# A change to a kernel

A Trainium2 kernel in raw Bass. Each change is traced through the code before it is run; then its result is given, and at the end why.

## The inputs

The reference program's inputs, by name, type and shape:

~~~text
x: float32 [4, 256, 256]
ctx_512: float32 [4, 256, 64]
g_xattn: float32 [2]
g_ffn: float32 [2]
L0_xattn_W_k: float32 [64, 64]
L0_xattn_b_k: float32 [64]
L0_xattn_ln_gamma: float32 [256]
L0_xattn_ln_beta: float32 [256]
L0_ffn_gate_w: float32 [32, 256]
L0_ffn_Wg: float32 [32, 256, 96]
L0_ffn_Wu: float32 [32, 256, 96]
L0_ffn_Wd: float32 [32, 96, 256]
L0_ffn_cWg: float32 [16, 256, 128]
L0_ffn_cWu: float32 [16, 256, 128]
L0_ffn_cWd: float32 [16, 128, 256]
L1_ffn_Wr: float32 [32, 256]
L1_ffn_br: float32 [32]
L1_ffn_W1: float32 [32, 128, 256]
L1_ffn_W2: float32 [32, 256, 128]
L1_ffn_Ws1: float32 [256, 256]
L1_ffn_Ws2: float32 [256, 256]
~~~

## The kernel

This version passes the check below. Parts that the changes do not touch are left out, as marked.

~~~python
from contextlib import ExitStack
import numpy as np
import concourse.bass as bass
from concourse import mybir
ALU = mybir.AluOpType
ACT = mybir.ActivationFunctionType
AX = mybir.AxisListType
F32 = mybir.dt.float32
F32R = mybir.dt.float32r
P = 128
NB = 4
S = 256
T = NB * S
NT = T // P
HALF = 512
D = 256
KC = D // P
CD = 64
HD = 8
KV = CD // HD
G = D // HD // KV
NH = KV * G
E = 32
TOP0, TOP1, GROUPS, GTOP = 4, 6, 8, 4
INTER0, CHUNKS0 = 96, 16
SMALL_SCALE = 0.05
ROUTE_SCALE = 2.5
NC0 = E * INTER0 // P + CHUNKS0
NC1 = D // P + E
W0 = 3 * D
W1 = 2 * D
SHARED = D // P
SEG = 32
NSEG = NC0 * P // SEG
GW = E + CHUNKS0
SENT = 3.0e38
TAKEN = -3.0e38
LN_EPS = 1e-5
SIM_EPS = 1e-6
SIM_SCALE = 1.0 / 16.0
QH = 8
WH = 4
VW = 2 * HD + 1
OW = HD + 1
WIN = VW * (WH - 1)
SCORE_SCALE = HD ** -0.5
def build(nc, x_d, ctx_d, ctxT_d, wkT_d, rows_d, router_d, ident_d, select_d, fold_d, w0_d, w1_d, out_d, cw0_d, cw1_d):
    with ExitStack() as ctx:
        def sb(name, shape, dt=F32):
            return ctx.enter_context(nc.sbuf_tensor(name, shape, dt))
        def sem(name):
            return ctx.enter_context(nc.semaphore(name))
        psum = ctx.enter_context(nc.psum_tensor("psum", [P, 8, 512], F32))
        bank = [psum[:, i, :] for i in range(8)]
        with ExitStack() as scope:
            def early(name, shape, dt=F32):
                return scope.enter_context(nc.sbuf_tensor(name, shape, dt))
            ctxT = early("ctxT", [CD + 1, T])
            ctx_tok = early("ctx_tok", [P, NT, KV, HD])
            kv = early("kv", [P, NT, CD])
            kvT = early("kvT", [CD, T])
            xnT = early("xnT", [P, NB, KC, S])
            outT = early("outT", [CD, NB, S])
        qS = sb("qS", [P, KV, T], F32R)
        with ExitStack() as scope:
            vw_all = scope.enter_context(nc.sbuf_tensor("vw_all", [P, 2, 2, KV, 2 * WIN + VW], F32R))
            vw_hi = scope.enter_context(nc.sbuf_tensor("vw_hi", [P, 2, 2, KV, 2 * WIN + VW], F32R))
            oq = scope.enter_context(nc.sbuf_tensor("oq", [WH * VW, 2, 2, S], F32))
        w_hi = sb("w_hi", [P, 2, W0], F32R)
        w_lo = sb("w_lo", [P, 2, W0], F32R)
        cwB = sb("cwB", [P, 2, T])
        nonlin = sb("nonlin", [P, 2, HALF])
        product = sb("product", [P, 2, HALF])
        act_hi = sb("act_hi", [P, 2, HALF], F32R)
        act_lo = sb("act_lo", [P, 2, HALF], F32R)
        w_raw = sb("w_raw", [P, 2, W0])
        ident = sb("ident", [P, P])
        select = sb("select", [GW, 2, P])
        wkT = sb("wkT", [CD + 1, CD])
        ctx_hi = sb("ctx_hi", [P, NT, KV, HD], F32R)
        ctx_lo = sb("ctx_lo", [P, NT, KV, HD], F32R)
        rows = sb("rows", [P, 2 * D + E + 4])
        gamma, beta = rows[:, 0:D], rows[:, D:2 * D]
        router_bias = rows[:, 2 * D:2 * D + E]
        fold = sb("fold", [WH * VW, WH * OW])
        router = sb("router", [P, 2, KC, E])
        router_hi = sb("router_hi", [P, 2, KC, E], F32R)
        router_lo = sb("router_lo", [P, 2, KC, E], F32R)
        tanh_g = sb("tanh_g", [P, 4])
        half_pow = sb("half_pow", [P, NT])
        x = sb("x", [P, NT, D])
        xn = sb("xn", [P, NT, D])
        xT_hi = sb("xT_hi", [P, KC, T], F32R)
        xT_lo = sb("xT_lo", [P, KC, T], F32R)
        bn = sb("bn", [P, NT, 6])
        mv = sb("mv", [P, NT, 2])
        var = sb("var", [P, NT])
        rstd = sb("rstd", [P, NT])
        neg_max = sb("neg_max", [P, NT])
        exp_sum = sb("exp_sum", [P, NT])
        coef = sb("coef", [P, NT])
        neg_mr = sb("neg_mr", [P, NT])
        logit = sb("logit", [P, NT, E + 4])
        mark = sb("mark", [P, NT, E + 4])
        top8 = sb("top8", [P, NT, 8])
        take = sb("take", [P, NT, 8])
        score = sb("score", [P, NT, E])
        chosen = sb("chosen", [P, NT, E])
        pair = sb("pair", [P, 6, NT * GROUPS])
        gsum = sb("gsum", [P, NT, GROUPS + 4])
        gmark = sb("gmark", [P, NT, GROUPS + 4])
        gtake = sb("gtake", [P, NT, 8])
        wsum = sb("wsum", [P, NT])
        cw = sb("cw", [P, NT, GW])
        cwT = sb("cwT", [GW, T])
        k_tok = sb("k_tok", [P, 2, KV, G, 32])
        q_tok = k_tok
        kS = sb("kS", [P, KV, T], F32R)
        row_max = sb("row_max", [P, NT, KV, G])
        neg_mT = sb("neg_mT", [QH, 2, S], F32R)
        ex = sb("ex", [P, 2, 4, S])
        with ExitStack() as scope:
            k_late = scope.enter_context(nc.sbuf_tensor("k_late", [P, NT // 2, KV, G, 32], F32))
        ex_hi = sb("ex_hi", [P, 3, 4, S], F32R)
        ex_lo = sb("ex_lo", [P, 3, 4, S], F32R)
        def keys(n):
            return k_tok[:, n % 2] if n < NT // 2 else k_late[:, n - NT // 2]
        o_rec = sb("o_rec", [P, 2, QH])
        o_tok = sb("o_tok", [P, 2, QH, HD])
        ctx_in, ctxtok_in, ident_in, rows_in = sem("ctx_in"), sem("ctxtok_in"), sem("ident_in"), sem("rows_in")
        select_in = sem("select_in")
        x_in = [sem("x_in0"), sem("x_in1")]
        w_in = [[sem("w0_in0"), sem("w0_in1")], [sem("w1_in0"), sem("w1_in1")]]
        mrow_in = sem("mrow_in")
        out_done = sem("out_done")
        chain = sem("chain")
        pool_chain = sem("pool_chain")
        ctx_split = sem("ctx_split")
        router_split = sem("router_split")
        consts_set = sem("consts_set")
        vw_set = sem("vw_set")
        tanh_done = sem("tanh_done")
        kv_ready, kv_saved = sem("kv_ready"), sem("kv_saved")
        ktok_ready, kT_ready, kT_saved = sem("ktok_ready"), sem("kT_ready"), sem("kT_saved")
        var_ready, rstd_ready, xn_ready = sem("var_ready"), sem("rstd_ready"), sem("xn_ready")
        xnT_ready, xnT_saved = sem("xnT_ready"), sem("xnT_saved")
        outT_ready, outT_saved = sem("outT_ready"), sem("outT_saved")
        sim_ready, simvar_ready, simr_ready = sem("sim_ready"), sem("simvar_ready"), sem("simr_ready")
        z_ready, e_ready = sem("z_ready"), sem("e_ready")
        xT_ready, xhi_ready, xlo_ready = sem("xT_ready"), sem("xhi_ready"), sem("xlo_ready")
# ... lines 151 to 160 left out
        def two(name):
            return [sem(name + "0"), sem(name + "1")]
# ... lines 163 to 170 left out
        st_ready, exp_done, av_step = sem("st_ready"), sem("exp_done"), sem("av_step")
        oq_saved, ot_ready, ot_read, o_added = sem("oq_saved"), sem("ot_ready"), sem("ot_read"), sem("o_added")
        x_done = [sem("x_done_A"), sem("x_done_B"), sem("x_done_D")]
        NCH = [NC0, NC1]
        WCOL = [W0, W1]
        XBANK = [[0, 1, 4, 2], [0, 1, 6, 7]]
        LTBANK = [(3, 7), (0, 1)]
        CWB = [(5, 7), (3, 2)]
        CWU = [(4, 6), (3, 2)]
        DONE0 = [0, 2 * SHARED]
        STEPS = 16
        NSTEP = NB * STEPS
        STATS_AT, APPLY_AT = {0: 1}, {1: 1}
        SPLIT_AT = {1: 2, 3: 3}
        QFLIP_AT = {2: 4, 3: 5, 5: 6, 7: 7}
        for nb in range(2, NB):
            at = (nb - 2) * STEPS
            STATS_AT[at + 6], APPLY_AT[at + 8] = nb, nb
            SPLIT_AT[at + 13], SPLIT_AT[at + 17] = 2 * nb, 2 * nb + 1
            for k in range(4):
                QFLIP_AT[at + (15, 17, 19, 21)[k]] = 4 * nb + k
        def ex_dve(step):
            return 2 if step == NSTEP - 1 else 1
        QBANK = (4, 3, 4, 3)
        D_STATS, D_APPLY, D_FLIP, D_LOGITS, D_STATS2, D_APPLY2, D_ROUTE = 4, 6, 8, 9, 9, 11, 10
        block = ctx.enter_context(nc.Block())
        @block.sync
        def _(sp):
            sp.dma_start(ctxT[:], ctxT_d).then_inc(ctx_in, 16)
            sp.dma_start(wkT[:], wkT_d).then_inc(ctx_in, 16)
            xt = x_d.rearrange("b (s p) d -> p (b s) d", p=P)
            sp.dma_start(x[:, 4:8], xt[:, 4:8]).then_inc(x_in[1], 16)
            sp.dma_start(rows[:], rows_d).then_inc(rows_in, 16)
            sp.dma_start(router[:], router_d).then_inc(rows_in, 16)
            sp.dma_start(select[:], select_d).then_inc(select_in, 16)
            sp.dma_start(fold[:], fold_d).then_inc(select_in, 16)
            def load(stage, c, slot):
                src = (w0_d, w1_d)[stage]
                sp.dma_start(w_raw[:, slot, 0:WCOL[stage]], src[c]).then_inc(w_in[stage][slot], 16)
            def load_cw(stage, c, slot):
                if stage == 0:
                    for s in range(P // SEG):
                        row = cw0_d[bass.ds(c * (P // SEG) + s, 1), :]
                        sp.dma_start(cwB[s * SEG:(s + 1) * SEG, slot, :],
                                     row.broadcast_to([SEG, T])).then_inc(cw_in[0][slot], 16)
                else:
                    row = cw1_d[bass.ds(c - SHARED, 1), :]
                    sp.dma_start(cwB[:, slot, :], row.broadcast_to([P, T])).then_inc(cw_in[1][slot], 16)
            def first_loads(stage):
                for slot in range(2):
                    if stage:
                        sp.wait_ge(wlo_done[0], NC0 - 1 + 2 * slot)
                    load(stage, slot, slot)
            def other_loads(stage, first):
                with sp.Fori(first, NCH[stage] // 2) as i:
                    for slot in range(2):
                        sp.wait_ge(wlo_done[stage], 2 * i + (slot - 1))
                        load(stage, 2 * i + slot, slot)
                        sp.wait_ge(gated_done[stage], 4 * i + (2 * slot - 2) - DONE0[stage])
                        load_cw(stage, 2 * i + slot, slot)
            first_loads(0)
            sp.wait_ge(cw_written[0], 64)
            load_cw(0, 1, 1)
            other_loads(0, 1)
            first_loads(1)
            for mq in range(4 * NB):
                b, q = mq // 4, mq % 4
                sp.wait_ge(mT_saved, mq + 1)
                for g in range(G):
                    sp.dma_start(qS[32 * g + 24:32 * g + 25, 2 * q:2 * q + 2, b * S:(b + 1) * S].bitcast(F32),
                                 neg_mT[g:QH:G, mq % 2, :].bitcast(F32)).then_inc(mrow_in, 16)
            for c in (2, 3):
                sp.wait_ge(wlo_done[1], c - 1)
                load(1, c, c % 2)
            sp.wait_ge(cw_written[1], 32)
            load_cw(1, 3, 1)
            other_loads(1, 2)
            ot = out_d.rearrange("b (s p) d -> p (b s) d", p=P)
            for q in range(4):
                sp.wait_ge(x_done[2], q + 1)
                sp.dma_start(ot[:, 2 * q:2 * q + 2], x[:, 2 * q:2 * q + 2]).then_inc(out_done, 16)
            sp.wait_ge(out_done, 64)
        @block.gpsimd
        def _(pool):
            pool.memset(half_pow[:], -0.5).then_inc(pool_chain, 1)
            pool.wait_ge(pool_chain, 1)
            def ln_rstd(group, tiles):
                pool.wait_ge(var_ready, group + 1)
                a, b = tiles[0], tiles[-1] + 1
                pool.tensor_tensor(rstd[:, a:b], var[:, a:b], half_pow[:, 0:b - a], ALU.pow).then_inc(rstd_ready, 1)
            def w_low(stage, c, slot, a=0, b=None):
                b = b or WCOL[stage]
                pool.wait_ge(whi_done[stage], c + 1)
                pool.tensor_tensor(w_lo[:, slot, a:b], w_raw[:, slot, a:b],
                                   w_hi[:, slot, a:b].bitcast(F32), ALU.subtract).then_inc(wlo_done[stage], 1)
            for h in range(2):
                ln_rstd(h, range(4 * h, 4 * h + 4))
            def sim_rstd(b):
                pool.wait_ge(simvar_ready, b + 1)
                pool.tensor_tensor(rstd[:, 2 * b:2 * b + 2], var[:, 2 * b:2 * b + 2],
                                   half_pow[:, 0:2], ALU.pow).then_inc(simr_ready, 1)
# ... lines 272 to 292 left out
            for vw in (vw_all, vw_hi):
                pool.memset(vw[:, :, :, :, WIN + HD:WIN + HD + 1].bitcast(F32), 1.0).then_inc(vw_set, 1)
            def values(b):
                if b >= 2:
                    pool.wait_ge(av_step, STEPS * (b - 1))
                for tc in range(2):
                    for vw, part, at in ((vw_all, ctx_hi, WIN), (vw_all, ctx_lo, WIN + HD + 1), (vw_hi, ctx_hi, WIN)):
                        pool.tensor_copy(vw[:, b % 2, tc, :, at:at + HD],
                                         part[:, 2 * b + tc].bitcast(F32)).then_inc(vw_set, 1)
# ... lines 302 to 318 left out
            def shared_low(blk):
                pool.wait_ge(acthi_done[1], blk + 1)
                if blk >= 2:
                    pool.wait_ge(down_done[1], blk - 1)
                pool.tensor_tensor(act_lo[:, blk % 2], nonlin[:, blk % 2], act_hi[:, blk % 2].bitcast(F32),
                                   ALU.subtract).then_inc(actlo_done[1], 1)
# ... lines 325 to 337 left out
        def _(sc):
            xt = x_d.rearrange("b (s p) d -> p (b s) d", p=P)
            sc.dma_start(x[:, 0:4], xt[:, 0:4]).then_inc(x_in[0], 16)
            sc.dma_start(ctx_tok[:], ctx_d.rearrange("b (s p) (j d) -> p (b s) j d", p=P, d=HD)).then_inc(ctxtok_in, 16)
            sc.dma_start(ident[:], ident_d).then_inc(ident_in, 16)
            def k_split(n):
                if n == 0:
                    sc.wait_ge(ctx_split, 2)
                    sc.wait_ge(consts_set, 2)
                if n >= NT // 2:
                    sc.wait_ge(late_set, 2)
                elif n >= 2:
                    sc.wait_ge(kT_ready, 2 * (n - 1))
                for part, src in ((0, ctx_hi), (1, ctx_hi), (2, ctx_lo)):
                    sc.activation(keys(n)[:, :, :, 8 * part:8 * part + 8],
                                  src[:, n].bitcast(F32).unsqueeze(2).broadcast_to([P, KV, G, HD]),
                                  ACT.Copy).then_inc(ktok_ready, 1)
            def k_save(n):
                for jh in range(2):
                    sc.wait_ge(kT_ready, 2 * n + jh + 1)
                    sc.activation(kS[:, 4 * jh:4 * jh + 4, n * P:(n + 1) * P],
                                  bank[(5 if n < NT // 2 else 6) + jh].rearrange("p (j t) -> p j t", j=4), ACT.Copy).then_inc(kT_saved, 1)
            sc.wait_ge(rows_in, 32)
            sc.activation(tanh_g[:], rows[:, 2 * D + E:2 * D + E + 4], ACT.Tanh).then_inc(tanh_done, 1)
            def kv_save(h):
                sc.wait_ge(kv_ready, 2 * h + 1)
                sc.activation(kvT[:, h * HALF:(h + 1) * HALF], bank[h][0:CD, :], ACT.Copy).then_inc(kv_saved, 1)
                sc.wait_ge(kv_ready, 2 * h + 2)
                sc.activation(kv[:, 4 * h:4 * h + 4].rearrange("p n c -> p (n c)"), bank[(2, 5)[h]][:, 0:4 * CD],
                              ACT.Copy).then_inc(kv_saved, 1)
            def xnT_save(b):
                sc.wait_ge(xnT_ready, b + 1)
                sc.activation(xnT[:, b].rearrange("p k s -> p (k s)"), bank[3 + b % 2],
                              ACT.Copy).then_inc(xnT_saved, 1)
            kv_save(0)
            xnT_save(0)
            for b in range(NB):
# ... lines 375 to 378 left out
                if b + 1 < NB:
                    xnT_save(b + 1)
            def w_high(stage, c, slot, a=0, b=None):
                b = b or WCOL[stage]
                sc.wait_ge(w_in[stage][slot], 8 * (c - slot) + 16)
                sc.activation(w_hi[:, slot, a:b], w_raw[:, slot, a:b], ACT.Copy).then_inc(whi_done[stage], 1)
            def x_high(stage, h):
                for k in range(KC):
                    u = 2 * h + k
                    sc.wait_ge(xT_ready, 4 * stage + u + 1)
                    sc.activation(xT_hi[:, k, h * HALF:(h + 1) * HALF], bank[XBANK[stage][u]], ACT.Copy).then_inc(xhi_ready, 1)
            def save_logits(stage, h):
                sc.wait_ge(lgT_ready, 2 * stage + h + 1)
                sc.activation(cwT[0:E, h * HALF:(h + 1) * HALF], bank[LTBANK[stage][h]][0:E, :],
                              ACT.Copy).then_inc(lgT_saved, 1)
            def silu(c, h, first=False):
                blk = 2 * c + h
                sc.wait_ge(gate_ready[0], blk + 1)
                if not first:
                    sc.wait_ge(act_done[0], blk - 1)
                sc.activation(nonlin[:, h], bank[2 * h], ACT.Silu).then_inc(nonlin_done[0], 1)
            def next_high(stage, c, slot, first=False):
                if not first:
                    sc.wait_ge(down_done[stage], 2 * c)
                w_high(stage, c + 1, 1 - slot)
            def experts(stage):
                def one(c, slot, last=False):
                    if stage == 0:
                        silu(c, 0)
                    if not last:
                        next_high(stage, c, slot)
                    if stage == 0:
                        silu(c, 1)
# ... lines 412 to 433 left out
            def save_cw(stage, h):
# ... lines 435 to 439 left out
                if stage:
                    sc.dma_start(cw1_d[:, half], cwT[0:E, half]).then_inc(cw_written[1], 16)
                    return
                big = INTER0 // SEG
                small = P // SEG
                sc.dma_start(cw0_d[0:E * big, half].rearrange("(e r) t -> e r t", r=big),
                             cwT[0:E, half].unsqueeze(1).broadcast_to([E, big, HALF])).then_inc(cw_written[0], 16)
                sc.dma_start(cw0_d[E * big:NSEG, half].rearrange("(e r) t -> e r t", r=small),
                             cwT[E:GW, half].unsqueeze(1).broadcast_to([CHUNKS0, small, HALF]))\
                    .then_inc(cw_written[0], 16)
            def save_spread(stage, h):
                sc.wait_ge(cwu_ready, 2 * stage + h + 1)
                sc.activation(cwB[:, 0, h * HALF:(h + 1) * HALF], bank[CWU[stage][h]], ACT.Copy).then_inc(cwu_saved, 1)
            def route_exp(group):
                sc.wait_ge(lmax_ready, group + 1)
                part = score[:] if group == 0 else score[:, 4 * group - 4:4 * group]
                sc.activation(part, part, ACT.Exp, scale=-1.0 if group else 1.0).then_inc(lexp_ready, 1)
            def exponentials(b):
                sc.wait_ge(z_ready, b + 1)
                for n in (2 * b, 2 * b + 1):
                    sc.activation(xn[:, n], xn[:, n], ACT.Exp, bias=neg_max[:, n:n + 1],
                                  accum_out=exp_sum[:, n:n + 1]).then_inc(e_ready, 1)
            def norm(b):
                sc.wait_ge(mr_ready, b + 1)
                for n in (2 * b, 2 * b + 1):
                    sc.activation(xn[:, n], x[:, n], ACT.Identity, bias=neg_mr[:, n:n + 1],
                                  scale=rstd[:, n:n + 1]).then_inc(xn_ready, 1)
# ... lines 467 to 495 left out
            def q_save(u):
                n, jh = u // 2, u % 2
                sc.wait_ge(qT_ready, u + 1)
                src = bank[QBANK[u] if u < 4 else 3]
                sc.activation(qS[:, 4 * jh:4 * jh + 4, n * P:(n + 1) * P],
                              src.rearrange("p (j t) -> p j t", j=4), ACT.Copy).then_inc(qT_saved, 1)
            def save_oq(qi):
                sc.wait_ge(av_step, 4 * (qi + 1))
                if qi >= 2:
                    sc.wait_ge(ot_ready, qi - 1)
                sc.activation(oq[:, qi % 2].rearrange("r g s -> r (g s)"), bank[6 + qi % 2][0:WH * VW, :], ACT.Copy).then_inc(oq_saved, 1)
            sc.activation(coef[:, 0:1], half_pow[:, 0:1], ACT.Exp).then_inc(exp_loaded, 1)
            def shared(blk):
                h = blk % 2
                sc.wait_ge(gate_ready[1], blk + 1)
                if blk >= 2:
                    sc.wait_ge(actlo_done[1], blk - 1)
                sc.activation(nonlin[:, h], bank[h], ACT.Relu).then_inc(relu_done, 1)
                sc.wait_ge(relu_done, blk + 1)
                sc.activation(nonlin[:, h], nonlin[:, h], ACT.Square).then_inc(square_done, 1)
                sc.wait_ge(square_done, blk + 1)
                if blk >= 2:
                    sc.wait_ge(down_done[1], blk - 1)
                sc.activation(act_hi[:, h], nonlin[:, h], ACT.Copy).then_inc(acthi_done[1], 1)
# ... lines 520 to 563 left out
        def _(pe):
            def flip(out, src, inc=None):
                n = src.shape[0]
                ins = pe.transpose(out, src, ident[0:n, 0:n])
                if inc is not None:
                    ins.then_inc(inc, 1)
            def kv_mm(h):
                pe.matmul(bank[h][0:CD, :], wkT[:], ctxT[:, h * HALF:(h + 1) * HALF],
                          start=True, stop=True).then_inc(kv_ready, 1)
                for n in range(4 * h, 4 * h + 4):
                    last = pe.matmul(bank[(2, 5)[h]][:, n % 4 * CD:(n % 4 + 1) * CD], ctxT[:, n * P:(n + 1) * P],
                                     wkT[:], start=True, stop=True)
                last.then_inc(kv_ready, 1)
# ... lines 577 to 579 left out
            def k_flip(n):
                pe.wait_ge(ktok_ready, 3 * (n + 1))
                for jh in range(2):
                    if n:
                        pe.wait_ge(kT_saved, 2 * n + jh - 1)
                    for jj in range(4):
                        src = keys(n)[:, 4 * jh + jj].rearrange("p g c -> p (g c)")
                        flip(bank[(5 if n < NT // 2 else 6) + jh][:, jj * P:(jj + 1) * P], src, kT_ready if jj == 3 else None)
            def xn_flip(b):
                pe.wait_ge(xn_ready, 2 * b + 2)
                if b >= 2:
                    pe.wait_ge(xnT_saved, b - 1)
                for k in range(KC):
                    for st in range(2):
                        u = 2 * k + st
                        flip(bank[3 + b % 2][:, u * P:(u + 1) * P], xn[:, 2 * b + st, k * P:(k + 1) * P],
                             xnT_ready if u == 3 else None)
            def out_mm(b):
                pe.wait_ge(xnT_saved, b + 1)
                pe.wait_ge(kv_saved, 2 if b < 2 else 4)
                if b:
                    pe.wait_ge(outT_saved, b)
                for k in range(KC):
                    last = pe.matmul(bank[7][0:CD, 0:S], kv[:, 2 * b + k], xnT[:, b, k],
                                     start=(k == 0), stop=(k == KC - 1))
                last.then_inc(outT_ready, 1)
            def sim_mm(b):
                pe.wait_ge(outT_saved, b + 1)
                if b == 1:
                    pe.wait_ge(kv_saved, 4)
                for st in range(2):
                    last = pe.matmul(bank[b][:, st * S:(st + 1) * S], outT[:, b, st * P:(st + 1) * P],
                                     kvT[:, b * S:(b + 1) * S], start=True, stop=True)
                last.then_inc(sim_ready, 1)
# ... lines 614 to 623 left out
            def x_flip(stage, h):
                if stage and h == 0:
                    pe.wait_ge(max_done, 32 * NB)
                for k in range(KC):
                    u = 2 * h + k
                    pe.wait_ge(xn_ready, (2 * stage + 1) * NT + 4 * h + 4)
                    for tt in range(4):
                        flip(bank[XBANK[stage][u]][:, tt * P:(tt + 1) * P], xn[:, 4 * h + tt, k * P:(k + 1) * P],
                             xT_ready if tt == 3 else None)
            def logits(stage, h):
                pe.wait_ge(router_split, 2)
                pe.wait_ge(xlo_ready, 4 * stage + 2 * h + 2)
                m = 0
                for rp, xp in ((router_hi, xT_hi), (router_lo, xT_hi), (router_hi, xT_lo)):
                    for k in range(KC):
                        last = pe.matmul(bank[LTBANK[stage][h]][0:E, :], rp[:, stage, k, :],
                                         xp[:, k, h * HALF:(h + 1) * HALF], start=(m == 0), stop=(m == 5))
                        m += 1
                last.then_inc(lgT_ready, 1)
            def logits_flip(stage, h):
                pe.wait_ge(lgT_saved, 2 * stage + h + 1)
                if stage:
                    pe.wait_ge(lmax_ready, 1 + h)
                for n in range(4 * h, 4 * h + 4):
                    flip(bank[2][:, n * E:(n + 1) * E], cwT[0:E, n * P:(n + 1) * P],
                         logits_ready if n % 4 == 3 else None)
            def experts(stage):
                def inner(out, col, slot, h, done):
                    m = 0
                    for wp, xp in ((w_hi, xT_hi), (w_hi, xT_lo), (w_lo, xT_hi)):
                        for k in range(KC):
                            last = pe.matmul(out, wp[:, slot, col + k * P:col + (k + 1) * P],
                                             xp[:, k, h * HALF:(h + 1) * HALF], start=(m == 0), stop=(m == 5))
                            m += 1
                    last.then_inc(done[stage], 1)
                def flip_cw(hh):
                    pe.wait_ge(cw_ready, (1, 2 + hh)[stage])
                    for tt in range(4):
                        flip(bank[CWB[stage][hh]][0:GW, tt * P:(tt + 1) * P], cw[:, 4 * hh + tt],
                             cwT_ready if tt == 3 else None)
                def spread_cw(hh):
                    if hh == 0:
                        pe.wait_ge(select_in, 32)
                    pe.wait_ge(cwT_saved, 2 * stage + hh + 1)
                    pe.matmul(bank[CWU[stage][hh]], select[:, stage, :], cwT[:, hh * HALF:(hh + 1) * HALF],
                              start=True, stop=True).then_inc(cwu_ready, 1)
                def down(blk, slot, h, first=False, final=False, p=None):
                    p = h if p is None else p
                    pe.wait_ge(acthi_done[stage], blk + 1)
                    for m, (ap, wp) in enumerate(((act_hi, w_hi), (act_hi, w_lo), (act_lo, w_hi))):
                        if m == 2:
                            pe.wait_ge(actlo_done[stage], blk + 1)
                        for tt in range(4):
                            n = 4 * h + tt
                            last = pe.matmul(bank[4 + n // 2][:, (n % 2) * D:(n % 2 + 1) * D],
                                             ap[:, p, tt * P:(tt + 1) * P], wp[:, slot, 0:D],
                                             start=first and n % 2 == 0 and m == 0, stop=final and m == 2,
                                             skip_group_check=True)
                    last.then_inc(down_done[stage], 1)
                def block_in(c, slot, h, first, shared_before=False):
                    blk = 2 * c + h
                    if h == 0:
                        pe.wait_ge(whi_done[stage], c + 1)
                        pe.wait_ge(wlo_done[stage], c + 1)
                    banks_free(blk, first, shared_before)
                    products_in(slot, h, h)
                def banks_free(blk, first=False, shared_before=False):
                    if first:
                        return
                    if stage == 0:
                        pe.wait_ge(nonlin_done[0], blk - 1)
                        pe.wait_ge(gated_done[0], blk - 1)
                    elif shared_before:
                        pe.wait_ge(relu_done, blk - 1)
                    else:
                        pe.wait_ge(act_done[1], blk - 1 - DONE0[1])
                def products_in(slot, h, p):
                    if stage:
                        inner(bank[p], D, slot, h, gate_ready)
                    else:
                        inner(bank[2 * p], D, slot, h, gate_ready)
                        inner(bank[2 * p + 1], 2 * D, slot, h, up_ready)
                def chunk(c, slot):
                    for h in range(2):
                        block_in(c, slot, h, False)
                        down(2 * c + h - 1, slot if h else 1 - slot, 1 - h)
                if stage == 0:
                    block_in(0, 0, 0, True)
# ... lines 712 to 722 left out
                    down(2, 1, 0)
                else:
                    block_in(0, 0, 0, True)
                    x_flip(1, 1)
# ... lines 727 to 743 left out
                    chunk(3, 1)
                with pe.Fori(2 if stage else 1, NCH[stage] // 2 - (1 - stage)) as i:
                    chunk(2 * i, 0)
                    chunk(2 * i + 1, 1)
# ... lines 748 to 772 left out
            def bank3_free():
                pe.wait_ge(qT_saved, flips["q"])
                if flips["m"]:
                    pe.wait_ge(mT_saved, flips["m"])
                if flips["o"]:
                    pe.wait_ge(ot_read, flips["o"])
            def q_flip(u):
                n, jh = u // 2, u % 2
                pe.wait_ge(qtok_ready, 3 * (n + 1))
                if u >= 4:
                    bank3_free()
                elif u >= 2:
                    pe.wait_ge(qT_saved, u - 1)
                for jj in range(4):
                    src = q_tok[:, n % 2, 4 * jh + jj].rearrange("p g c -> p (g c)")
                    to = bank[QBANK[u] if u < 4 else 3]
                    flip(to[:, jj * P:(jj + 1) * P], src, qT_ready if jj == 3 else None)
                flips["q"] += 1
            def s_mm(gs):
                b, jp, st, g = gs // 32, gs // 8 % 4, gs // 4 % 2, gs % 4
                pe.wait_ge(qT_saved, 2 * (2 * b + st + 1))
                if gs >= 3:
                    pe.wait_ge(max_done, gs - 2)
                for jj in range(2):
                    j = 2 * jp + jj
                    last = pe.matmul(bank[gs % 3][:, jj * S:(jj + 1) * S],
                                     qS[32 * g:32 * g + 32, j, (2 * b + st) * P:(2 * b + st + 1) * P],
                                     kS[32 * g:32 * g + 32, j, b * S:(b + 1) * S], start=True, stop=True)
                last.then_inc(s_ready, 1)
            def max_flip(mq):
                b, q = mq // 4, mq % 4
                pe.wait_ge(max_done, 8 * (mq + 1))
                bank3_free()
                for st in range(2):
                    flip(bank[3][0:QH, st * P:(st + 1) * P],
                         row_max[:, 2 * b + st, 2 * q:2 * q + 2].rearrange("p j g -> p (j g)"),
                         mT_ready if st == 1 else None)
                flips["m"] += 1
            def st_mm(step):
                b, q, gp, tc = step // STEPS, step // 4 % 4, step // 2 % 2, step % 2
                if step % 4 == 0:
                    pe.wait_ge(mrow_in, 64 * (step // 4 + 1))
                if step:
                    pe.wait_ge(exp_done, step)
                for jj in range(2):
                    for gi in range(2):
                        g, j = 2 * gp + gi, 2 * q + jj
                        last = pe.matmul(bank[4 + gi][:, jj * S:(jj + 1) * S],
                                         kS[32 * g:32 * g + 32, j, b * S + tc * P:b * S + (tc + 1) * P],
                                         qS[32 * g:32 * g + 32, j, b * S:(b + 1) * S], start=True, stop=True)
                last.then_inc(st_ready, 1)
            def av_mm(step):
                b, q, gp, tc = step // STEPS, step // 4 % 4, step // 2 % 2, step % 2
                qi = step // 4
                pe.wait_ge(exlo_done, step + 1)
                pe.wait_ge(exlo2_done, step + 1)
                if step == 0:
                    pe.wait_ge(kT_saved, 2 * NT)
                if step % STEPS == 0:
                    pe.wait_ge(vw_set, 6 * b + 8)
                if step % 4 == 0 and qi >= 2:
                    pe.wait_ge(oq_saved, qi - 1)
                m = 0
                for gi in range(2):
                    for jj in range(2):
                        at = WIN - VW * (2 * jj + gi)
                        for vp, ep in ((vw_all, ex_hi), (vw_hi, ex_lo)):
                            last = pe.matmul(bank[6 + qi % 2][0:WH * VW, gp * S:(gp + 1) * S],
                                             vp[:, b % 2, tc, 2 * q + jj, at:at + WH * VW],
                                             ep[:, step % 3, 2 * gi + jj, :],
                                             start=(tc == 0 and m == 0), stop=(tc == 1 and m == 7))
                            m += 1
                last.then_inc(av_step, 1)
            def o_flip(qi):
                pe.wait_ge(oq_saved, qi + 1)
                bank3_free()
                for st in range(2):
                    to = bank[3][:, st * OW * QH:(st + 1) * OW * QH]\
                        .rearrange("p (j g r) -> p g j r", j=2, g=2)
                    for gp in range(2):
                        last = pe.matmul(to[:, gp], oq[:, qi % 2, gp, st * P:(st + 1) * P],
                                         fold[:].rearrange("r (j c) -> r j c", j=2), start=True, stop=True)
                last.then_inc(ot_ready, 1)
                flips["o"] += 1
            for u in range(4):
                q_flip(u)
            for gs in range(8):
                s_mm(gs)
                if gs == 1:
                    pe.wait_ge(x_done[1], 4)
                if gs in (1, 4):
                    k_flip(NT // 2 + gs // 3)
            max_flip(0)
            for gs in range(8, 14):
                s_mm(gs)
                if gs in (8, 10):
                    k_flip(NT // 2 + gs // 2 - 2)
            st_mm(0)
            for gs in range(14, 16):
                s_mm(gs)
            for step in range(NSTEP):
                b, k = step // STEPS, step % STEPS
                if step:
                    st_mm(step)
# ... lines 877 to 882 left out
                if step in QFLIP_AT:
                    q_flip(QFLIP_AT[step])
                if step % 4 == 0 and step // 4 + 1 < 4 * NB:
                    max_flip(step // 4 + 1)
                if step % 4 == 2 and step > 4:
                    o_flip(step // 4 - 1)
                if b == NB - 1 and k == D_FLIP:
                    x_flip(1, 0)
                if b == NB - 1 and k == D_LOGITS:
                    logits(1, 0)
                if b == NB - 1 and k == D_ROUTE:
                    logits_flip(1, 0)
            av_mm(NSTEP - 2)
# ... lines 896 to 899 left out
        def _(ve):
            steps = [0]
            def step(ins):
                ins.then_inc(chain, 1)
                steps[0] += 1
            def settled():
                ve.wait_ge(chain, steps[0])
            def over(ap, shape):
                return ap.broadcast_to(shape)
            ve.memset(k_tok[:, :, :, :, 24:32], 0.0).then_inc(consts_set, 1)
            ve.wait_ge(consts_set, 1)
            ve.memset(k_tok[:, :, :, :, 24:25], 1.0).then_inc(consts_set, 1)
            def ln_stats(tiles, negative=False):
                for n in tiles:
                    step(ve.bn_stats(bn[:, n], x[:, n]))
                settled()
                for n in tiles:
                    step(ve.bn_aggr(mv[:, n], bn[:, n]))
                settled()
                a, b = tiles[0], tiles[-1] + 1
                if negative:
                    step(ve.tensor_scalar(neg_mr[:, a:b], mv[:, a:b, 0], -1.0, None, ALU.mult))
                ve.tensor_scalar_add(var[:, a:b], mv[:, a:b, 1], LN_EPS).then_inc(var_ready, 1)
            def ln_apply(group, tiles):
                ve.wait_ge(rstd_ready, group + 1)
                for n in tiles:
                    ve.tensor_scalar(xn[:, n], x[:, n], mv[:, n, 0:1], rstd[:, n:n + 1],
                                     ALU.subtract, ALU.mult).then_inc(xn_ready, 1)
            def pair_of(b):
                return (2 * b, 2 * b + 1)
# ... lines 930 to 933 left out
            def sim_stats(b):
                ve.wait_ge(sim_ready, b + 1)
                for st in range(2):
                    step(ve.bn_stats(bn[:, 2 * b + st], bank[b][:, st * S:(st + 1) * S]))
                settled()
                for st in range(2):
                    step(ve.bn_aggr(mv[:, 2 * b + st], bn[:, 2 * b + st]))
                settled()
                ve.tensor_scalar_add(var[:, 2 * b:2 * b + 2], mv[:, 2 * b:2 * b + 2, 1],
                                     SIM_EPS / SIM_SCALE ** 2).then_inc(simvar_ready, 1)
# ... lines 944 to 956 left out
            def sim_add(b):
                ve.wait_ge(e_ready, 2 * b + 2)
                ve.wait_ge(tanh_done, 1)
                step(ve.reciprocal(coef[:, 2 * b:2 * b + 2], exp_sum[:, 2 * b:2 * b + 2]))
                settled()
                step(ve.tensor_scalar(coef[:, 2 * b:2 * b + 2], coef[:, 2 * b:2 * b + 2], tanh_g[:, 0:1], None, ALU.mult))
                settled()
                for n in (2 * b, 2 * b + 1):
                    ve.scalar_tensor_tensor(x[:, n], xn[:, n], coef[:, n:n + 1], x[:, n],
                                            ALU.mult, ALU.add).then_inc(x_done[0], 1)
            def x_low(stage, h):
                for k in range(KC):
                    u = 2 * h + k
                    ve.wait_ge(xhi_ready, 4 * stage + u + 1)
                    ve.tensor_tensor(xT_lo[:, k, h * HALF:(h + 1) * HALF], bank[XBANK[stage][u]],
                                     xT_hi[:, k, h * HALF:(h + 1) * HALF].bitcast(F32), ALU.subtract).then_inc(xlo_ready, 1)
# ... lines 973 to 1000 left out
            def choose(values, taken, width, top, taker, out, a, b):
                for n in range(a, b):
                    step(ve.max(top8[:, n], values[:, n, 0:width]))
                settled()
                step(ve.tensor_copy(taker[:, a:b, 0:top], top8[:, a:b, 0:top]))
                settled()
                for n in range(a, b):
                    step(ve.match_replace(taken[:, n], taker[:, n], values[:, n], TAKEN))
                settled()
                step(ve.tensor_tensor(out[:, a:b], taken[:, a:b, 0:width], values[:, a:b, 0:width], ALU.not_equal))
                settled()
# ... lines 1012 to 1031 left out
            def route_softmax():
# ... lines 1033 to 1044 left out
                settled()
                ve.tensor_scalar(small, small, SMALL_SCALE, None, ALU.mult).then_inc(cw_ready, 1)
            def route_sigmoid(h, part):
                a, b = 4 * h, 4 * h + 4
                s, n4 = score[:, a:b], 4 * GROUPS
                in_group = pair[:, 0].rearrange("p (n g) -> p n g", g=GROUPS)
                if part == 0:
                    ve.wait_ge(logits_ready, 3 + h)
                    ve.tensor_tensor(s, bank[2][:, a * E:b * E].rearrange("p (n e) -> p n e", e=E),
                                     over(router_bias.unsqueeze(1), [P, b - a, E]), ALU.add).then_inc(lmax_ready, 1)
                if part == 1:
                    ve.wait_ge(lexp_ready, 2 + h)
# ... lines 1057 to 1087 left out
            def add_y(stage, q):
                n = 2 * NCH[stage]
                ve.wait_ge(down_done[stage], n if q // 2 else (n - 2, n - 1)[stage])
                xq = x[:, 2 * q:2 * q + 2].rearrange("p n d -> p (n d)")
                ve.scalar_tensor_tensor(xq, bank[4 + q], tanh_g[:, 2 + stage:3 + stage], xq,
                                        ALU.mult, ALU.add).then_inc(x_done[1 + stage], 1)
            def experts(stage):
                def block_act(c, slot, h, first=False, weights="loaded", blk=None, p=None):
                    if blk is None:
                        blk, p = 2 * c + h, h
                    gated, act = product[:, 0], product[:, 1]
                    w = cwB[:, slot, h * HALF:(h + 1) * HALF]
                    if weights == "loaded":
                        if stage == 0:
                            ve.wait_ge(cw_in[0][slot], 32 * (c + slot))
                        else:
                            ve.wait_ge(cw_in[1][slot], 8 * (c + (slot - 2)))
                    elif weights == "selected":
                        ve.wait_ge(cwu_saved, 2 * stage + h + 1)
                    if stage == 0:
# ... lines 1108 to 1111 left out
                        ve.tensor_tensor(act, gated, nonlin[:, p], ALU.mult).then_inc(act_done[0], 1)
                    else:
                        ve.wait_ge(gate_ready[1], blk + 1)
                        ve.scalar_tensor_tensor(gated, bank[p], 0.0, w, ALU.max, ALU.mult).then_inc(gated_done[1], 1)
# ... lines 1116 to 1124 left out
                if stage == 0:
# ... lines 1126 to 1131 left out
                    ve.memset(k_late[:, :, :, :, 24:25], 1.0).then_inc(late_set, 1)
                else:
                    x_low(1, 1)
                    for part in range(5):
# ... lines 1136 to 1139 left out
                    for h in range(2):
                        block_act(3, 1, h)
                with ve.Fori(2 if stage else 1, NCH[stage] // 2 - (1 - stage)) as i:
                    for slot in range(2):
                        for h in range(2):
# ... lines 1145 to 1156 left out
            def q_split(n):
                q8 = xn[:, n].rearrange("p (j g d) -> p j g d", g=G, d=HD)
                buf = q_tok[:, n % 2]
                ve.wait_ge(xn_ready, 2 * NT + n + 1)
                if n >= 2:
                    ve.wait_ge(qT_ready, 2 * (n - 1))
                ve.tensor_copy(buf[:, :, :, 0:8].bitcast(F32R), q8).then_inc(qtok_ready, 1)
                ve.wait_ge(qtok_ready, 3 * n + 1)
                ve.tensor_tensor(buf[:, :, :, 8:16], q8, buf[:, :, :, 0:8], ALU.subtract).then_inc(qtok_ready, 1)
                ve.tensor_copy(buf[:, :, :, 16:24], buf[:, :, :, 0:8]).then_inc(qtok_ready, 1)
            def unit_max(gs):
                b, jp, st, g = gs // 32, gs // 8 % 4, gs // 4 % 2, gs % 4
                ve.wait_ge(s_ready, gs + 1)
                ve.tensor_reduce(row_max[:, 2 * b + st, 2 * jp:2 * jp + 2, g],
                                 bank[gs % 3].rearrange("p (j t) -> p j t", j=2), AX.X, ALU.max).then_inc(max_done, 1)
            def save_max(mq):
                ve.wait_ge(mT_ready, mq + 1)
                if mq >= 2:
                    ve.wait_ge(mrow_in, 64 * (mq - 1))
                ve.tensor_scalar(neg_mT[:, mq % 2], bank[3][0:QH, 0:S], -1.0, None, ALU.mult).then_inc(mT_saved, 1)
            def add_o(qi):
                b, q = qi // 4, qi % 4
                ve.wait_ge(ot_ready, qi + 1)
                ot = bank[3][:, 0:2 * QH * OW].rearrange("p (s i c) -> p s i c", s=2, c=OW)
                step(ve.reciprocal(o_rec[:], ot[:, :, :, HD]))
                settled()
                ve.tensor_tensor(o_tok[:], ot[:, :, :, 0:HD], over(o_rec[:].unsqueeze(3), [P, 2, QH, HD]),
                                 ALU.mult).then_inc(ot_read, 1)
                ve.wait_ge(ot_read, qi + 1)
                xs = x[:, 2 * b:2 * b + 2, q * QH * HD:(q + 1) * QH * HD]
                ve.scalar_tensor_tensor(xs, o_tok[:].rearrange("p s i d -> p s (i d)"), tanh_g[:, 1:2], xs,
                                        ALU.mult, ALU.add).then_inc(o_added, 1)
            ln_apply(6, pair_of(0))
            q_split(0)
            q_split(1)
            for q in range(1, 4):
                add_y(0, q)
            for gs in range(8):
                unit_max(gs)
            save_max(0)
            for gs in range(8, 16):
                unit_max(gs)
            for st in range(NSTEP):
                b, k = st // STEPS, st % STEPS
                ahead = 8 * (st // 4 + 2) + 2 * (st % 4)
                if ahead < 32 * NB:
                    unit_max(ahead)
                    unit_max(ahead + 1)
                ve.wait_ge(exhi_done, st + 1)
                if st >= 3:
                    ve.wait_ge(av_step, st - 2)
                ve.tensor_tensor(ex_lo[:, st % 3, 0:ex_dve(st)], ex[:, st % 2, 0:ex_dve(st)],
                                 ex_hi[:, st % 3, 0:ex_dve(st)].bitcast(F32), ALU.subtract).then_inc(exlo_done, 1)
                if st % 4 == 0 and st // 4 + 1 < 4 * NB:
                    save_max(st // 4 + 1)
                if st % 4 == 2 and st > 4:
                    add_o(st // 4 - 1)
                if st in STATS_AT:
# ... lines 1215 to 1244 left out
def _layouts(v):
    f = np.float32
    def split_rows(w):
        return w.reshape(KC, P, -1).transpose(1, 0, 2)
    def inner_first(w):
        return w.transpose(1, 0, 2).reshape(D, -1)
    def chunks(up, n):
        return up.reshape(KC, P, n, P).transpose(2, 1, 0, 3).reshape(n, P, KC * P)
    gate = np.concatenate([inner_first(v["L0_ffn_Wg"]), inner_first(v["L0_ffn_cWg"])], 1)
    up = np.concatenate([inner_first(v["L0_ffn_Wu"]), inner_first(v["L0_ffn_cWu"])], 1)
    down = np.concatenate([v["L0_ffn_Wd"].reshape(-1, D), v["L0_ffn_cWd"].reshape(-1, D)], 0)
    w0 = np.concatenate([down.reshape(NC0, P, D), chunks(gate, NC0), chunks(up, NC0)], 2)
    up1 = np.concatenate([v["L1_ffn_Ws1"], v["L1_ffn_W1"].reshape(-1, D)], 0).T
    down1 = np.concatenate([v["L1_ffn_Ws2"].T, v["L1_ffn_W2"].transpose(0, 2, 1).reshape(-1, D)], 0)
    w1 = np.concatenate([down1.reshape(NC1, P, D), chunks(up1, NC1)], 2)
    ctx = v["ctx_512"].reshape(T, CD)
    row = np.concatenate([v["L0_xattn_ln_gamma"], v["L0_xattn_ln_beta"], v["L1_ffn_br"], v["g_xattn"], v["g_ffn"]])
    router = np.stack([split_rows(v["L0_ffn_gate_w"].T), split_rows(v["L1_ffn_Wr"].T)], 1)
    select = np.zeros((GW, 2, P), f)
    select[np.arange(P) // INTER0, 0, np.arange(P)] = 1.0
    select[0, 1] = 1.0
    fold = np.zeros((WH, VW, WH, OW), f)
    for i in range(WH):
        fold[i, 0:OW, i, 0:OW] = np.eye(OW)
        fold[i, OW:VW, i, 0:HD] = np.eye(HD)
    fold = fold.reshape(WH * VW, WH * OW)
    return {
        "x": v["x"],
        "ctx": v["ctx_512"],
        "ctxT": np.concatenate([ctx.T, np.ones((1, T), f)], 0),
        "wkT": np.concatenate([v["L0_xattn_W_k"].T, v["L0_xattn_b_k"][None]], 0),
        "rows": np.broadcast_to(row, (P, row.size)),
        "router": router,
        "ident": np.eye(P, dtype=f),
        "select": select,
        "fold": fold,
        "w0": w0,
        "w1": w1,
    }
def kernel(**inputs):
    import concourse.bacc as bacc
    from concourse.bass_utils import run_bass_kernel_spmd
    laid = _layouts({k: np.asarray(a) for k, a in inputs.items()})
    nc = bacc.Bacc("TRN2", target_bir_lowering=False, num_devices=1)
    arrays, args = {}, []
    for name, a in laid.items():
        a = np.ascontiguousarray(a)
        arrays[f"in_{name}"] = a
        args.append(nc.dram_tensor(f"in_{name}", a.shape, mybir.dt.from_np(a.dtype), kind="ExternalInput").ap())
    args.append(nc.dram_tensor("out_x", (NB, S, D), F32, kind="ExternalOutput").ap())
    args.append(nc.dram_tensor("cw0_scratch", (NSEG, T), F32).ap())
    args.append(nc.dram_tensor("cw1_scratch", (E, T), F32).ap())
    build(nc, *args)
    r = run_bass_kernel_spmd(nc, [arrays], core_ids=[0])
    return r.results[0]["out_x"]
~~~

## The check

Each version is built for the chip and then run in the instruction-level simulator with its race detector on. The run must end, and the outputs must be finite and agree with the reference within bounds. A version can fail by a data race, a semaphore race, a deadlock, NaN or inf, wrong values, a read of memory that it has not written, or a refusal by the build. The simulator fills memory that was never written with NaN and refuses most reads of bytes that still belong to an earlier tile. The race detector takes semaphore waits and drains, with what follows from them, as order. Queue order serves between TensorE's matmuls and transposes, except in the row-tile case below; on another engine it does not order a compute instruction's write after an earlier compute instruction's read, whatever the distance. It also counts as data races, when nothing orders them, two engines on one PSUM bank and 32-partition quadrant, reads included; two matmuls from different row tiles of one tiling mode into one bank and quadrant; and two Pool instructions in which different Q7 cores both read or both write the same 16 partitions, the cores being counted from each operand's start partition. A wait on an engine's compute instruction covers its earlier compute instructions. Most reads of SBUF or PSUM bytes last written under another tensor's name are refused, padding included.

## Change 1, to the kernel above

~~~diff
--- before.py
+++ after.py
@@ -40,11 +40,11 @@
 SIM_SCALE = 1.0 / 16.0
 QH = 8
 WH = 4
-VW = 2 * HD + 1
 OW = HD + 1
+VW = 2 * OW
 WIN = VW * (WH - 1)
 SCORE_SCALE = HD ** -0.5
-def build(nc, x_d, ctx_d, ctxT_d, wkT_d, rows_d, router_d, ident_d, select_d, fold_d, w0_d, w1_d, out_d, cw0_d, cw1_d):
+def build(nc, x_d, ctx_d, ctxT_d, wkT_d, rows_d, router_d, ident_d, select_d, w0_d, w1_d, out_d, cw0_d, cw1_d):
     with ExitStack() as ctx:
         def sb(name, shape, dt=F32):
             return ctx.enter_context(nc.sbuf_tensor(name, shape, dt))
@@ -66,6 +66,9 @@
             vw_all = scope.enter_context(nc.sbuf_tensor("vw_all", [P, 2, 2, KV, 2 * WIN + VW], F32R))
             vw_hi = scope.enter_context(nc.sbuf_tensor("vw_hi", [P, 2, 2, KV, 2 * WIN + VW], F32R))
             oq = scope.enter_context(nc.sbuf_tensor("oq", [WH * VW, 2, 2, S], F32))
+            o_rec = scope.enter_context(nc.sbuf_tensor("o_rec", [P, 2 * QH], F32))
+            o_tok = scope.enter_context(nc.sbuf_tensor("o_tok", [P, 2 * QH, 2, HD], F32))
+            o_sum = scope.enter_context(nc.sbuf_tensor("o_sum", [P, 2 * QH, HD], F32))
         w_hi = sb("w_hi", [P, 2, W0], F32R)
         w_lo = sb("w_lo", [P, 2, W0], F32R)
         cwB = sb("cwB", [P, 2, T])
@@ -82,7 +85,6 @@
         rows = sb("rows", [P, 2 * D + E + 4])
         gamma, beta = rows[:, 0:D], rows[:, D:2 * D]
         router_bias = rows[:, 2 * D:2 * D + E]
-        fold = sb("fold", [WH * VW, WH * OW])
         router = sb("router", [P, 2, KC, E])
         router_hi = sb("router_hi", [P, 2, KC, E], F32R)
         router_lo = sb("router_lo", [P, 2, KC, E], F32R)
@@ -125,8 +127,6 @@
         ex_lo = sb("ex_lo", [P, 3, 4, S], F32R)
         def keys(n):
             return k_tok[:, n % 2] if n < NT // 2 else k_late[:, n - NT // 2]
-        o_rec = sb("o_rec", [P, 2, QH])
-        o_tok = sb("o_tok", [P, 2, QH, HD])
         ctx_in, ctxtok_in, ident_in, rows_in = sem("ctx_in"), sem("ctxtok_in"), sem("ident_in"), sem("rows_in")
         select_in = sem("select_in")
         x_in = [sem("x_in0"), sem("x_in1")]
@@ -203,7 +203,6 @@
             sp.dma_start(rows[:], rows_d).then_inc(rows_in, 16)
             sp.dma_start(router[:], router_d).then_inc(rows_in, 16)
             sp.dma_start(select[:], select_d).then_inc(select_in, 16)
-            sp.dma_start(fold[:], fold_d).then_inc(select_in, 16)
             def load(stage, c, slot):
                 src = (w0_d, w1_d)[stage]
                 sp.dma_start(w_raw[:, slot, 0:WCOL[stage]], src[c]).then_inc(w_in[stage][slot], 16)
@@ -663,7 +662,7 @@
                              cwT_ready if tt == 3 else None)
                 def spread_cw(hh):
                     if hh == 0:
-                        pe.wait_ge(select_in, 32)
+                        pe.wait_ge(select_in, 16)
                     pe.wait_ge(cwT_saved, 2 * stage + hh + 1)
                     pe.matmul(bank[CWU[stage][hh]], select[:, stage, :], cwT[:, hh * HALF:(hh + 1) * HALF],
                               start=True, stop=True).then_inc(cwu_ready, 1)
@@ -847,12 +846,10 @@
                 pe.wait_ge(oq_saved, qi + 1)
                 bank3_free()
                 for st in range(2):
-                    to = bank[3][:, st * OW * QH:(st + 1) * OW * QH]\
-                        .rearrange("p (j g r) -> p g j r", j=2, g=2)
+                    to = bank[3][:, st * VW * QH:(st + 1) * VW * QH].rearrange("p (j g r) -> p g j r", j=2, g=2)
                     for gp in range(2):
-                        last = pe.matmul(to[:, gp], oq[:, qi % 2, gp, st * P:(st + 1) * P],
-                                         fold[:].rearrange("r (j c) -> r j c", j=2), start=True, stop=True)
-                last.then_inc(ot_ready, 1)
+                        flip(to[:, gp], oq[:, qi % 2, gp, st * P:(st + 1) * P],
+                             ot_ready if st == 1 and gp == 1 else None)
                 flips["o"] += 1
             for u in range(4):
                 q_flip(u)
@@ -1177,14 +1174,16 @@
             def add_o(qi):
                 b, q = qi // 4, qi % 4
                 ve.wait_ge(ot_ready, qi + 1)
-                ot = bank[3][:, 0:2 * QH * OW].rearrange("p (s i c) -> p s i c", s=2, c=OW)
-                step(ve.reciprocal(o_rec[:], ot[:, :, :, HD]))
-                settled()
-                ve.tensor_tensor(o_tok[:], ot[:, :, :, 0:HD], over(o_rec[:].unsqueeze(3), [P, 2, QH, HD]),
+                ot = bank[3][:, 0:2 * QH * VW].rearrange("p (n h c) -> p n h c", h=2, c=OW)
+                step(ve.reciprocal(o_rec[:], ot[:, :, 0, HD]))
+                settled()
+                ve.tensor_tensor(o_tok[:], ot[:, :, :, 0:HD], over(o_rec[:].unsqueeze(2).unsqueeze(3), [P, 2 * QH, 2, HD]),
                                  ALU.mult).then_inc(ot_read, 1)
                 ve.wait_ge(ot_read, qi + 1)
+                step(ve.tensor_tensor(o_sum[:], o_tok[:, :, 0], o_tok[:, :, 1], ALU.add))
+                settled()
                 xs = x[:, 2 * b:2 * b + 2, q * QH * HD:(q + 1) * QH * HD]
-                ve.scalar_tensor_tensor(xs, o_tok[:].rearrange("p s i d -> p s (i d)"), tanh_g[:, 1:2], xs,
+                ve.scalar_tensor_tensor(xs, o_sum[:].rearrange("p (s i) d -> p s (i d)", s=2), tanh_g[:, 1:2], xs,
                                         ALU.mult, ALU.add).then_inc(o_added, 1)
             ln_apply(6, pair_of(0))
             q_split(0)
@@ -1263,11 +1262,6 @@
     select = np.zeros((GW, 2, P), f)
     select[np.arange(P) // INTER0, 0, np.arange(P)] = 1.0
     select[0, 1] = 1.0
-    fold = np.zeros((WH, VW, WH, OW), f)
-    for i in range(WH):
-        fold[i, 0:OW, i, 0:OW] = np.eye(OW)
-        fold[i, OW:VW, i, 0:HD] = np.eye(HD)
-    fold = fold.reshape(WH * VW, WH * OW)
     return {
         "x": v["x"],
         "ctx": v["ctx_512"],
@@ -1277,7 +1271,6 @@
         "router": router,
         "ident": np.eye(P, dtype=f),
         "select": select,
-        "fold": fold,
         "w0": w0,
         "w1": w1,
     }
~~~

### Trace

1. Hunks in order.
   - Constants: `VW` 17→18, `OW` still 9, `WIN` 51→54; `fold_d` leaves the signature.
   - Scope: `o_rec`, `o_tok`, `o_sum` are allocated after `oq` in the scope that closes before `w_hi`; `o_tok` doubles and `o_sum` is new.
   - Tensor `fold` and the old `o_rec`, `o_tok` go.
   - SP: the fold DMA goes; PE: the `select_in` wait drops 32→16.
   - `o_flip`: matmuls against `fold` become transposes into bank 3.
   - `add_o`: reads 288 columns of bank 3, adds hi and lo halves in `o_sum`.
   - Host: `fold` array and its entry go.

2. Window widths. The tensors are 2·54+18 = 126 wide. `at = WIN - VW * (2 * jj + gi)` gives 54, 36, 18, 0, and `at:at + WH * VW` spans 72; the largest end is 54+72 = 126, in bounds. The output uses 72 partitions of bank 6 or 7, and `oq` has 72 rows.

3. Column meaning. `values` writes ctx_hi at 54..61 and ctx_lo at 63..70; the memset ahead of it puts the ones at 62. Column 71 is new padding. Who writes it? `vw_hi` already needs zeros in its unfilled columns, and the zeroing is among the lines left out after `sim_rstd`, so column 71 cannot be decided here. Its value lands in row 18·i+17, whose transposed column is h=1, c=8. `add_o` reads only `0:HD` of both halves and `HD` of half 0, so the result does not use it.

4. `o_flip`. Source `oq[:, qi % 2, gp, st*P:...]` is [72, 128] F32 and the identity is [72, 72] F32. Row 36·jj+18·gi+c goes to `to[:, gp]`, shape [128, 2, 36], 72 elements. For st=1 the region is columns 144..287, under 512. With (j g r), n = 8s+4j+2gp+gi, the order that `xs` expects. The fp32 transpose into PSUM never accumulates here, and other quadrants hold no open group in bank 3. The increment remains one per `qi`, on st=1, gp=1, and TensorE completes matmuls in program order. `bank3_free` is untouched. The destination is 3-D while the identity is 2-D; the element counts agree, and nothing printed forbids it.

5. `select_in`. One DMA of 16 remains, and the wait asks for 16: exact.

6. `add_o` arithmetic and order. The reciprocal reads [P,16] and writes [P,16]; `settled()` follows. The multiply reads [P,16,2,8] from PSUM with one SBUF operand, so one PSUM input only. `ve.wait_ge(ot_read, qi + 1)` precedes the add into `o_sum`, and `settled()` precedes the final read. Can the next call's `o_sum` write pass the earlier `scalar_tensor_tensor` read? The next call's own `settled()` after its reciprocal waits on a later Vector instruction, which covers the earlier one. That closes it.

7. Addresses, from the start of the closed scope, bytes per partition.
   - `vw_all`: 2·2·8·126·4 = 16128, so 0–16128; `vw_hi` 16128–32256.
   - `oq`: 2·2·256·4 = 4096, so 32256–36352.
   - `o_rec`: 64, so 36352–36416.
   - `o_tok`: 16·2·8·4 = 1024, so 36416–37440.
   - `o_sum`: 512, so 37440–37952.

   The tensors allocated next reuse the same start: `w_hi` 0–6144, `w_lo` to 12288, `cwB` to 20480, `nonlin` to 24576, `product` to 28672, `act_hi` to 32768, `act_lo` to 36864, `w_raw` 36864–43008 (slot 0: 36864–39936). Before the change `oq` ended at 30464+4096 = 34560, inside `act_lo`; nothing reached `w_raw`. Now `o_tok` covers the last 448 bytes of `act_lo` and the first 576 of `w_raw` slot 0, and `o_sum` lies wholly in `w_raw` slot 0 (its bytes 576–1088).

8. Are those `w_raw` bytes idle during attention? SP runs `first_loads(1)` before the `for mq` loop. For slot 0 it waits `wlo_done[0] >= NC0 - 1`; NC0 = 24+16 = 40, so 39. It then issues `load(1, 0, 0)`, writing `w_raw[:, 0, 0:512]`, bytes 36864–38912. That is the prefetch of stage 1's chunk 0, issued near the end of stage 0. The bytes overlap both `o_tok` and `o_sum`.

9. Is the DMA write ordered against `add_o`? Its completion raises `w_in[1][0]`. The printed waiter is ScalarE in `w_high`: `sc.wait_ge(w_in[stage][slot], 8 * (c - slot) + 16)`. That instruction writes `w_hi` slot 0, bytes 0–3072, which lie in the b%2=0 half of `vw_all` (0–8064). `av_mm` still reads that half for batch 2, through step 47, so `w_high(1, 0, 0)` must come after the reads of the bytes that it writes. `add_o(0)` runs at Vector step 6.
   The chain to `add_o(0)` is `ot_ready`, `oq_saved`, `av_step`, `mrow_in`. The `mrow_in` DMAs follow the load on the SP queue, but the skill's DMA page says completion is not FIFO per issuing engine. Hence `mrow_in` does not show that the load landed. The first overlapping write, `o_tok` for qi=0, has no completion wait on that load.

10. Middle and last trips. `add_o(1)` to `add_o(11)` repeat the overwrite ahead of the earliest safe `w_high(1, 0, 0)`. Even if the load had landed first, `w_high` would then read `w_raw` slot 0 bytes last written under the names `o_tok` and `o_sum`. That is a refused read, or wrong weights on the chip. Batch 3's calls could also meet the ScalarE and Pool reads of the slot; those call sites are left out.

11. Remaining overlaps. `o_rec` sits in `act_lo`; its stage 0 readers are TensorE `down` matmuls, and `add_y(0, 3)` waits the last `down_done[0]` before any `add_o`. `oq` over `act_lo` has the same shelter through `av_step` work that follows. `vw_all` and `vw_hi` move by under 2 KiB inside tensors they already shared, and their initial waits are left out.

12. Weighing. Layout, counts and folding arithmetic hold. The fault is placement: `o_tok` and `o_sum` now live on `w_raw` slot 0 while the stage 1 prefetch is writing it with no order to VectorE. The unordered DMA and VectorE writes are met at `add_o(0)`, before the mis-named read in `w_high`. The forecast is a data race, with the refused read as the second candidate.

Verdict before the run: it fails with a data race (chance of passing: 4 in 100).

### Result

The version failed with a data race.

~~~text
RaceCondition: Single-core race (core 0)
WRITE(o_tok) without proper synchronization with prior op WRITE(w_raw) that updates w1_in0 to 16, but this WRITE only waited on w1_in0 >= 0. The prior op is SDMA packets on HWDGE queue of SP (qSPDynamicHW) engines 0,1,2,3,4,5,6,7,8,9,10,11,12,13,14,15 (#202 on engine 0).
Prior Instruction I-153 :  SP DMACopy wait:S[wlo_done0]>=39 out=[dt.float32@w_raw_set:[[1536, 128], [1, 512]]] in=[dt.float32@in_w1_set:[[512, 128], [1, 512]]] queue=qSPDynamicHW mode=Copy oob_is_err=True cce_op=AluOpType.bypass single_packet=False ant_dge_precooked=True  update:S[w1_in0]+=16
Current Instruction I-4800 : DVE TensorTensor wait:S[chain]>=115 out=[dt.float32@o_tok_set:[[256, 128], [1, 256]]] in=[dt.float32@psum_set+1536:[[4096, 128], [9, 32], [1, 8]], dt.float32@o_rec_set:[[16, 128], [1, 16], [0, 2], [0, 8]]] op=AluOpType.mult  update:S[ot_read]++1
~~~

## Trying a fix

Steps 7 to 9 found this fault. The message's DVE write is `o_tok`, I-4800, made by `add_o`; it waited on `w1_in0 >= 0`, against I-153, the stage 1 load into `w_raw` behind `wlo_done0>=39`. The repair must place `o_tok` and `o_sum`, with neighbour `o_rec`, outside the reused scope.

~~~diff
--- before.py
+++ after.py
@@ -67,7 +67,4 @@
             vw_hi = scope.enter_context(nc.sbuf_tensor("vw_hi", [P, 2, 2, KV, 2 * WIN + VW], F32R))
             oq = scope.enter_context(nc.sbuf_tensor("oq", [WH * VW, 2, 2, S], F32))
-            o_rec = scope.enter_context(nc.sbuf_tensor("o_rec", [P, 2 * QH], F32))
-            o_tok = scope.enter_context(nc.sbuf_tensor("o_tok", [P, 2 * QH, 2, HD], F32))
-            o_sum = scope.enter_context(nc.sbuf_tensor("o_sum", [P, 2 * QH, HD], F32))
         w_hi = sb("w_hi", [P, 2, W0], F32R)
         w_lo = sb("w_lo", [P, 2, W0], F32R)
@@ -128,4 +125,7 @@
         def keys(n):
             return k_tok[:, n % 2] if n < NT // 2 else k_late[:, n - NT // 2]
+        o_rec = sb("o_rec", [P, 2 * QH])
+        o_tok = sb("o_tok", [P, 2 * QH, 2, HD])
+        o_sum = sb("o_sum", [P, 2 * QH, HD])
         ctx_in, ctxtok_in, ident_in, rows_in = sem("ctx_in"), sem("ctxtok_in"), sem("ident_in"), sem("rows_in")
         select_in = sem("select_in")
~~~

The three tensors get bytes of their own after `ex_lo`, so the prefetch meets no Vector write and `w_raw` keeps its name. The sizes of the printed tensors then add up to 210144 bytes per partition, under about 208 KiB, against 209264 originally. The scope now ends with `oq` at 36352, below `w_raw` at 36864. The remaining risk is a later fault hidden so far: the padding column of the value windows, or stage 1 writes over the slightly longer `vw_hi` and `oq`. Those look sheltered by TensorE order. Chance of passing: 82 in 100.

The patched version passed the check.

The pass bears out the cause: the prefetch and `add_o` no longer share bytes. The patch cures the fault, keeps the transposes and gives up only the reuse of scope bytes for three small tensors, with no wait added. The try says that `o_rec` must move too, but `o_rec` ended at 36416 in the scope, short of `w_raw` at 36864, so the reported race did not require its move; no run tested the moves one by one. The forecast's "padding column" and shelter doubts did not show; they rest partly on left-out lines. The patched version was not run on a chip.

## Why change 1 failed

Bytes that a closed scope hands to a later allocation are safe only if accesses to the same bytes under the two names are ordered wherever at least one of them is a write, and if no name's data is still needed when the other name overwrites it. For an access that must follow a DMA, the Trainium skill's page "DMA: Bandwidth & Descriptors" gives the ordering role to that DMA's completion semaphore. In the kernel before the change `oq` ended at 34560, short of `w_raw`, and `o_rec` and `o_tok` were separate allocations. A chip would be harmed: if the load landed first, `w_high(1, 0, 0)` would read weights overwritten by `add_o`. This was not run, and it rests on step 9's placing of `w_high(1, 0, 0)`, whose call site is left out.

The trace in hindsight. Steps 7 to 9 decided it: the byte map, the prefetch in `first_loads(1)`, and the missing wait on `w_in[1][0]`.

Two details are false, and neither touches the verdict. Step 10 puts `add_o(11)` ahead of the earliest safe `w_high(1, 0, 0)`, but `add_o(11)` follows `oq_saved` 12 and so `av_step` 48, the very point that frees that half of `vw_all`; of the calls it lists, those through `add_o(8)` can come before `av_mm`'s last read of bytes 0–2048 for batch 2, at step 38. Step 9 gives `w_high(1, 0, 0)` bytes 0–3072, which is the whole slot; stage 1 writes 512 columns, bytes 0–2048.

Step 3 left column 71 open, because the zeroing is likely in left-out lines, and step 11 rests partly on left-out waits. The patched version keeps the transposes, the 72-row windows and the `select_in` wait of 16, which settles those doubts for the check. Step 10's refused read was never reached; the patched version does not have it, since `o_tok` and `o_sum` no longer lie in the reused scope.

To carry over. When a tensor is added to a scope whose bytes later allocations reuse, add up its new end address and list every tensor it now covers. For each DMA into those bytes, check that it is issued after a wait that covers the last access to the new tensor, or that the first access to the new tensor follows its full completion count and the loaded data is no longer needed.
